# A change to a kernel

A Trainium2 kernel in Tile for eight cores. Each change is traced through the code before it is run; then its result is given, and at the end why.

## The inputs

From the reference program:

~~~python
kernel_name = 'mk_adj_preln_d1_adj_r2_a94aad'
_drawn_inputs = setup_float32
def setup_float32(seed: int=0):
    np.random.seed(seed)
    _w = jnp.asarray
    def _rec_inputs():
        import jax
        import jax.numpy as jnp
        _gk = jax.random.key(0)
        x = 7.22e-05 + 1 * jax.random.normal(jax.random.fold_in(_gk, 1), (8, 1024, 512), jnp.float32)
        _a = jax.random.bernoulli(jax.random.fold_in(_gk, 2), 0.015625, (8, 1024, 1024))
        _a = jnp.logical_or(_a, jnp.swapaxes(_a, -1, -2))
        _a = jnp.logical_or(_a, jnp.eye(1024, dtype=bool))
        _af = _a.astype(jnp.float32)
        _af = _af * jax.random.uniform(jax.random.fold_in(_gk, 3), (8, 1024, 1024), jnp.float32, 0.05, 4.42607)
        adj = _af
        return (x, adj)
    x, adj = _rec_inputs()
    def _L0_gnn_setup():
        import jax, jax.numpy as jnp
        import numpy as np
        NUM_HEADS = 16
        key = jax.random.key(0)
        ks = jax.random.split(key, 7)
        B, N, D = (16, 256, 512)
        return {'x': jax.random.normal(ks[0], (B, N, D), dtype=jnp.float32), 'spatial_encoding': jax.random.normal(ks[1], (B, N, N), dtype=jnp.float32), 'edge_encoding': jax.random.normal(ks[2], (B, N, N), dtype=jnp.float32), 'Wq': jax.random.normal(ks[3], (D, D), dtype=jnp.float32) * D ** (-0.5), 'Wk': jax.random.normal(ks[4], (D, D), dtype=jnp.float32) * D ** (-0.5), 'Wv': jax.random.normal(ks[5], (D, D), dtype=jnp.float32) * D ** (-0.5), 'Wo': jax.random.normal(ks[6], (D, D), dtype=jnp.float32) * D ** (-0.5)}
    _L0_gnn_all = _L0_gnn_setup()
    _L0_gnn_in = {k: v for k, v in _L0_gnn_all.items() if k in ('Wq', 'Wk', 'Wv', 'Wo')}
    del _L0_gnn_all
    return {'x': x, 'adj': adj, 'L0_gnn_Wq': _L0_gnn_in['Wq'], 'L0_gnn_Wk': _L0_gnn_in['Wk'], 'L0_gnn_Wv': _L0_gnn_in['Wv'], 'L0_gnn_Wo': _L0_gnn_in['Wo']}
def setup_float32(seed=0):
    import zlib
    import numpy as np
    out = dict(_drawn_inputs(seed))
    spreads = {}
    factors = {'L0_gnn_Wq': 3.331, 'L0_gnn_Wk': 3.282}
    for name, (base, spread) in spreads.items():
        noise = np.random.default_rng([zlib.crc32(name.encode()), seed]).standard_normal(out[name].shape)
        drawn = base * np.exp(spread * noise) if base else spread * noise
        out[name] = jnp.asarray(drawn.astype(out[name].dtype))
    for name, factor in factors.items():
        out[name] = (out[name] * factor).astype(out[name].dtype)
    return out
def setup_inputs():
    return {k: jnp.asarray(v).astype(jnp.bfloat16) for k, v in setup_float32(0).items()}
~~~

## The kernel

This version passes the check below.

~~~python
from concourse import mybir
import concourse.bass as bass
import concourse.masks as masks
BF = mybir.dt.bfloat16
F32 = mybir.dt.float32
ACTF = mybir.ActivationFunctionType
ALU = mybir.AluOpType
ET_ = mybir.EngineType
N, D, H, HD = 1024, 512, 16, 32
NT = N // 128
KT = D // 128
HG = 4
CH = 256
NCH = N // CH
SCALE = D ** -0.5
EPS = 1e-5
LAG = 5
FIRST_AV = 10
TAIL = 12
ADJ_AT = (16, 20, 24, 28, 32, 36, 40, 44)
ADJ_MAX, REC_MIN, REC_MAX = 16.0, 1e-30, 1e13
OPEN_AT = 50
def input_shard_spec():
    ax = ("core_a", "core_b", "hbm")
    return {"x": (ax, None, None), "adj": (ax, None, None)}
def kernel(tc, ins, outs):
    nc = tc.nc
    x, adj = ins["x"], ins["adj"]
    out = outs[0]
    with (
        tc.sbuf_pool(name="const", bufs=1) as cp,
        tc.psum_pool(name="ps_s", bufs=2) as ps_s,
        tc.psum_pool(name="ps_a", bufs=1) as ps_a,
        tc.psum_pool(name="ps_m", bufs=1) as ps_m,
    ):
        xs = cp.tile([128, NT, D], BF, name="xs")
        xr = x[0].rearrange("(t p) d -> p t d", p=128)
        wall = cp.tile([128, 4, KT, D], BF, name="wall")
        wraw = {nm: wall[:, i] for i, nm in enumerate(("Wk", "Wq", "Wv", "Wo"))}
        wr = {nm: ins["L0_gnn_" + nm][:, :].rearrange("(t p) d -> p t d", p=128) for nm in wraw}
        adjs = cp.tile([128, NT, N], BF, name="adjs")
        ar = adj[0].rearrange("(t p) m -> p t m", p=128)
        for i in range(2):
            nc.sync.dma_start(out=xs[:, 2 * i:2 * i + 2, :], in_=xr[:, 2 * i:2 * i + 2, :])
        for nm in ("Wk", "Wq"):
            nc.sync.dma_start(out=wraw[nm][:, 0, :], in_=wr[nm][:, 0, :])
        nc.sync.dma_start(out=xs[:, 4:8, :], in_=xr[:, 4:8, :])
        nc.sync.dma_start(out=wraw["Wv"], in_=wr["Wv"])
        nc.sync.dma_start(out=adjs[:, 0:2, :], in_=ar[:, 0:2, :])
        nc.sync.dma_start(out=adjs[:, 2:4, :], in_=ar[:, 2:4, :])
        for nm in ("Wk", "Wq"):
            nc.sync.dma_start(out=wraw[nm][:, 1:4, :], in_=wr[nm][:, 1:4, :])
        for c in (2, 3):
            nc.sync.dma_start(out=adjs[:, 2 * c:2 * c + 2, :], in_=ar[:, 2 * c:2 * c + 2, :])
        nc.sync.dma_start(out=wraw["Wo"], in_=wr["Wo"])
        warm = cp.tile([128, 512], BF, name="warm")
        nc.gpsimd.memset(warm[:], 0.0)
        ident = cp.tile([128, 128], BF, name="ident")
        masks.make_identity(nc, ident[:])
        Vx = [cp.tile([128, H, HD + 1], BF, name=f"V{t}") for t in range(NT)]
        for t in range(NT):
            nc.gpsimd.memset(Vx[t][:, :, HD:HD + 1], 1.0)
        hT = [[cp.tile([128, 2, 512], BF, name=f"hT{h}{k}") for k in range(2)] for h in range(2)]
        hn = [cp.tile([128, D], BF, name=f"hn{t}") for t in range(NT)]
        wkq = [cp.tile([128, 2, KT, 128], BF, name=f"wkq{g}") for g in range(HG)]
        wT = {nm: cp.tile([128, KT, D], BF, name="T" + nm) for nm in ("Wv", "Wo")}
        qT = [cp.tile([128, N], BF, name=f"qT{g}") for g in range(HG)]
        kT = [cp.tile([128, N], BF, name=f"kT{g}") for g in range(HG)]
        ET = [cp.tile([128, NT, CH], BF, name=f"ET{c}") for c in range(NCH)]
        recs = cp.tile([128, NT, H], F32, name="recs")
        good = cp.tile([128, NT * H + NT], BF, name="good")
        ones = cp.tile([128, 16], BF, name="ones")
        nc.gpsimd.memset(ones[:], 1.0)
        flag_all = cp.tile([1, 8, 16], F32, name="flag_all")
        flag_i = cp.tile([1, 1], mybir.dt.int32, name="flag_i")
        with (
            tc.sbuf_pool(name="work", bufs=2) as wp,
            tc.sbuf_pool(name="pp", bufs=12) as pp,
            tc.manual_schedule(engines={ET_.PE, ET_.Activation, ET_.DVE, ET_.Pool, ET_.SP}),
        ):
            def dummy(n, pool=None, name="misc"):
                p = (pool or ps_m).tile([128, 512], F32, name=name)
                for i in range(n):
                    nc.tensor.matmul(p[:], warm[:, 0:128], warm[:], start=True, stop=True, skip_group_check=True)
            sts = [cp.tile([128, 4, 6], F32, name=f"st{hf}") for hf in range(2)]
            def bn(t):
                nc.vector.bn_stats(sts[t // 4][:, t % 4, :], xs[:, t, :])
            def ln_stats(hf):
                ts = range(hf * 4, hf * 4 + 4)
                st = sts[hf]
                mv = wp.tile([128, 4, 2], F32, name="mv")
                for j, t in enumerate(ts):
                    nc.vector.bn_aggr(mv[:, j, :], st[:, j, :])
                ve = wp.tile([128, 4], F32, name="ve")
                nc.vector.tensor_scalar(ve[:], mv[:, :, 1], EPS, None, op0=ALU.add)
                sd = wp.tile([128, 4], F32, name="sd")
                nc.scalar.activation(sd[:], ve[:], ACTF.Sqrt)
                rs = wp.tile([128, 4], F32, name="rs")
                nc.vector.reciprocal(rs[:], sd[:])
                return mv, rs
            def ln_norm(hf, mv, rs, on_act, on_pool):
                nb = wp.tile([128, 4], F32, name="nb")
                nc.vector.scalar_tensor_tensor(nb[:], mv[:, :, 0], -1.0, rs[:], op0=ALU.mult, op1=ALU.mult)
                for j in range(4):
                    t = hf * 4 + j
                    if j in on_act:
                        nc.scalar.activation(hn[t][:], xs[:, t, :], ACTF.Identity, bias=nb[:, j:j + 1],
                                             scale=rs[:, j:j + 1])
                    else:
                        eng = nc.gpsimd if j in on_pool else nc.vector
                        eng.tensor_scalar(hn[t][:], xs[:, t, :], rs[:, j:j + 1], nb[:, j:j + 1],
                                          op0=ALU.mult, op1=ALU.add)
            def trans_h(hf, evac1):
                ps = [ps_m.tile([128, 2, 512], BF, name="misc"), ps_a.tile([128, 2, 512], BF, name="po")]
                for j in range(4):
                    for kt in range(KT):
                        nc.tensor.transpose(ps[kt // 2][:, kt % 2, j * 128:(j + 1) * 128],
                                            hn[hf * 4 + j][:, kt * 128:(kt + 1) * 128], ident[:])
                nc.vector.tensor_scalar(hT[hf][0][:], ps[0][:], 0.0, None, op0=ALU.max)
                evac1(hT[hf][1][:], ps[1][:])
            def relu_act(o, i):
                nc.scalar.activation(o, i, ACTF.Relu)
            def relu_dve(o, i):
                nc.vector.tensor_scalar(o, i, 0.0, None, op0=ALU.max)
            bank = {"pool": (ps_m, "misc")}
            done = {(0, 0, 0), (1, 0, 0)}
            def bank_tile(shape, dt):
                pool, name = bank["pool"]
                return pool.tile(shape, dt, name=name)
            def job_kq(g, copy=nc.vector.tensor_copy):
                p = {}
                def step(i):
                    if i == 0:
                        p[0] = bank_tile([128, 2, KT, 128], BF)
                    nm = ("Wk", "Wq")[i]
                    for kt in range(KT):
                        nc.tensor.transpose(p[0][:, i, kt, :], wraw[nm][:, g, kt * 128:(kt + 1) * 128], ident[:])
                    if i == 1:
                        copy(wkq[g][:], p[0][:])
                return [lambda i=i: step(i) for i in range(2)]
            def job_trans(nm, kh, copy=nc.vector.tensor_copy):
                p = {}
                def step(k2):
                    if k2 == 0:
                        p[0] = bank_tile([128, 2, 512], BF)
                    kt = kh * 2 + k2
                    for ot in range(KT):
                        nc.tensor.transpose(p[0][:, k2, ot * 128:(ot + 1) * 128],
                                            wraw[nm][:, ot, kt * 128:(kt + 1) * 128], ident[:])
                    if k2 == 1:
                        copy(wT[nm][:, kh * 2:kh * 2 + 2, :], p[0][:])
                return [lambda i=i: step(i) for i in range(2)]
            def job_proj(which, g, hf):
                p = {}
                dst = (kT, qT)[which]
                def step(kt):
                    if kt == 0:
                        p[0] = bank_tile([128, 512], F32)
                    nc.tensor.matmul(p[0][:], wkq[g][:, which, kt, :], hT[hf][kt // 2][:, kt % 2, :],
                                     start=kt == 0, stop=kt == KT - 1)
                    if kt == KT - 1:
                        nc.vector.tensor_copy(dst[g][:, hf * 512:(hf + 1) * 512], p[0][:])
                        done.add((which, g, hf))
                return [lambda i=i: step(i) for i in range(KT)]
            def job_v(t):
                p = {}
                def step(kt):
                    if kt == 0:
                        p[0] = bank_tile([128, H, HD], F32)
                    nc.tensor.matmul(p[0][:], hT[t // 4][kt // 2][:, kt % 2, (t % 4) * 128:(t % 4 + 1) * 128],
                                     wT["Wv"][:, kt, :], start=kt == 0, stop=kt == KT - 1)
                    if kt == KT - 1:
                        nc.vector.tensor_copy(Vx[t][:, :, 0:HD], p[0][:])
                        done.add(("v", t))
                return [lambda i=i: step(i) for i in range(KT)]
            def make_E(c):
                p = ps_s.tile([128, NT, CH], BF, name="s")
                for mt in range(NT):
                    for j in range(2):
                        nc.tensor.transpose(p[:, mt, j * 128:(j + 1) * 128],
                                            adjs[:, 2 * c + j, mt * 128:(mt + 1) * 128], ident[:])
                nc.scalar.activation(ET[c][:], p[:], ACTF.Exp, scale=2.0)
            def run(job):
                for s in job:
                    s()
            bank["pool"] = (ps_s, "s")
            dummy(8)
            for t in range(4):
                bn(t)
            mv0, rs0 = ln_stats(0)
            run(job_kq(0, copy=nc.scalar.copy))
            ln_norm(0, mv0, rs0, (2,), (3,))
            bn(4)
            bn(5)
            dummy(3, ps_s, "s")
            trans_h(0, relu_act)
            run(job_trans("Wv", 0, nc.scalar.copy))
            bn(6)
            bn(7)
            pk = ps_m.tile([128, 512], F32, name="misc")
            pq = ps_a.tile([128, 512], F32, name="po")
            for w, p in ((0, pk), (1, pq)):
                for kt in range(KT):
                    nc.tensor.matmul(p[:], wkq[0][:, w, kt, :], hT[0][kt // 2][:, kt % 2, :],
                                     start=kt == 0, stop=kt == KT - 1)
            mv1, rs1 = ln_stats(1)
            nc.scalar.copy(qT[0][:, 0:512], pq[:])
            nc.vector.tensor_copy(kT[0][:, 0:512], pk[:])
            ln_norm(1, mv1, rs1, (), (3,))
            BLK = [(0, 256), (256, 256), (512, 256), (768, 256), (768, 128), (896, 128)]
            phases = ([(c, 0) for c in range(NCH)] + [(c, g) for g in range(1, HG) for c in (0, 1)]
                      + [(c, g) for c in (2, 4, 5) for g in range(1, HG)])
            tiles = [(c, g, tp, h) for c, g in phases for tp in range(NT * BLK[c][1] // 512) for h in range(4)]
            units = [tiles[i:i + 3] for i in range(0, len(tiles), 3)]
            NU = len(units)
            fill = []
            fill.append([2, job_proj(0, 0, 1)])
            fill += [[4, job_trans("Wv", 1)]]
            for t, d in zip(range(NT), (8, 9, 9, 10, 11, 12, 12, 13)):
                fill.append([d, job_v(t)])
                if t == 4:
                    fill.append([10, job_proj(1, 0, 1)])
            for g in range(1, HG):
                d = 20 + 10 * (g - 1)
                fill += [[d, job_kq(g)], [d, job_proj(0, g, 0)], [d, job_proj(1, g, 0)], [d, job_proj(0, g, 1)]]
            fill += [[46, job_trans("Wo", 0)], [46, job_trans("Wo", 1)]]
            for g in range(1, HG):
                fill.append([47 + 5 * g, job_proj(1, g, 1)])
            E_AT = {1: 0, 5: 1, 10: 2, 15: 3}
            state = {"P": {}, "po": None, "oT": {}, "frac": 0.0}
            def geom(c, tp):
                n0, w = BLK[c]
                nk = 512 // w
                return n0, w, [tp * nk + k for k in range(nk)]
            def do_S(u):
                needed = {k for c, g, tp, h in units[u] for m in geom(c, tp)[2]
                          for k in ((0, g, m // 4), (1, g, BLK[c][0] // 512))}
                while not needed <= done:
                    one_step(u, True)
                ps = ps_s.tile([128, 3, 512], F32, name="s")
                n = len(units[u])
                for k in range(4):
                    for j, (c, g, tp, h) in enumerate(units[u]):
                        n0, w, mts = geom(c, tp)
                        if k >= len(mts):
                            continue
                        mt = mts[k]
                        nc.tensor.matmul(ps[:, j, k * w:(k + 1) * w],
                                         kT[g][h * 32:(h + 1) * 32, mt * 128:(mt + 1) * 128],
                                         qT[g][h * 32:(h + 1) * 32, n0:n0 + w],
                                         start=k == 0, stop=k == len(mts) - 1, skip_group_check=True)
                P = pp.tile([128, 3, 512], BF, name="P")
                nc.scalar.activation(P[:, 0:n], ps[:, 0:n], ACTF.Exp, scale=SCALE)
                state["P"][u] = P
            def do_mult(u):
                P = state["P"][u]
                eng = nc.gpsimd if (u % 4 == 3 and u < NU - TAIL) else nc.vector
                j = 0
                while j < len(units[u]):
                    c, g, tp, h = units[u][j]
                    e = j
                    while e < len(units[u]) and units[u][e][:3] == (c, g, tp):
                        e += 1
                    n0, w, mts = geom(c, tp)
                    eb = ET[n0 // CH][:, mts[0]:mts[-1] + 1, n0 % CH:n0 % CH + w]
                    Pv = P[:, j:e].rearrange("p j (k n) -> p j k n", n=w)
                    if e - j > 1:
                        eng.tensor_tensor(Pv, Pv, eb.unsqueeze(1).to_broadcast([128, e - j, len(mts), w]),
                                          op=ALU.mult)
                    else:
                        eng.tensor_tensor(Pv[:, 0], Pv[:, 0], eb, op=ALU.mult)
                    j = e
            av = [(u, j) for u in range(NU) for j in range(len(units[u]))]
            def do_AV(it):
                left = 4
                while av and left and max(av[0][0] + (LAG if av[0][0] < NU - TAIL else 2), FIRST_AV) <= it:
                    u, j = av[0]
                    c, g, tp, h = units[u][j]
                    n0, w, mts = geom(c, tp)
                    if not {("v", m) for m in mts} <= done:
                        break
                    av.pop(0)
                    left -= 1
                    P = state["P"][u]
                    if tp == 0 and h == 0:
                        state["po"] = ps_a.tile([128, w // 128, 4, HD + 1], F32, name="po")
                    po = state["po"]
                    for k, mt in enumerate(mts):
                        for nt in range(w // 128):
                            nc.tensor.matmul(po[:, nt, h, :], P[:, j, k * w + nt * 128:k * w + nt * 128 + 128],
                                             Vx[mt][:, g * 4 + h, :],
                                             start=(mt == 0 and h == 0 and nt == 0),
                                             stop=(mt == NT - 1 and h == 3 and nt == w // 128 - 1),
                                             skip_group_check=True)
                    if mts[-1] == NT - 1 and h == 3:
                        end_phase(c, g)
                        break
            def end_phase(c, g):
                print("DBG end", c, g, state["it"], "fill", len(fill), [(j[0], len(j[1])) for j in fill[:6]])
                po = state["po"]
                ntn = BLK[c][1] // 128
                t0 = BLK[c][0] // 128
                rec = recs[:, t0:t0 + ntn, g * 4:g * 4 + 4]
                nc.vector.reciprocal(rec, po[:, :, :, HD])
                on = wp.tile([128, ntn, 4, HD], BF, name=f"on{ntn}")
                nc.vector.tensor_tensor(on[:], po[:, :, :, 0:HD],
                                        rec.unsqueeze(3).to_broadcast([128, ntn, 4, HD]), op=ALU.mult)
                add_job(1, 1, [lambda: phase_T(c, g, on)])
            later = []
            def add_job(wait, slack, job):
                later.append((state["it"] + wait, [state["it"] + wait + slack, job]))
            def release(it, force=False):
                for item in list(later):
                    if item[0] <= it or force:
                        later.remove(item)
                        at = 1 if fill and len(fill[0]) == 3 else 0
                        while at < len(fill) and fill[at][0] <= item[1][0]:
                            at += 1
                        fill.insert(at, item[1])
            oTt = [cp.tile([128, HG, 128], BF, name=f"oT{t}") for t in range(NT)]
            def phase_T(c, g, on):
                n0, w = BLK[c]
                ntn = w // 128
                p = bank_tile([128, ntn, 128], BF)
                for nt in range(ntn):
                    nc.tensor.transpose(p[:, nt, :], on[:, nt].rearrange("p h d -> p (h d)"), ident[:])
                for nt in range(ntn):
                    nc.vector.tensor_copy(oTt[n0 // 128 + nt][:, g, :], p[:, nt, :])
                if g == HG - 1 and c < len(BLK) - 1:
                    y = wp.tile([128, ntn, D], BF, name=f"y{ntn}")
                    for nt in range(ntn):
                        add_job(1, 2 + nt, job_out(c, nt, ntn, y))
            def job_out(c, nt, ntn, y):
                p = {}
                t = BLK[c][0] // 128 + nt
                def step(g):
                    if g == 0:
                        p[0] = bank_tile([128, 512], F32)
                    nc.tensor.matmul(p[0][:], oTt[t][:, g, :], wT["Wo"][:, g, :], start=g == 0, stop=g == HG - 1)
                    if g == HG - 1:
                        nc.vector.tensor_tensor(y[:, nt, :], p[0][:], xs[:, t, :], op=ALU.add)
                        if nt == ntn - 1:
                            sends.append((state["it"] + 1, c, y))
                return [lambda i=i: step(i) for i in range(HG)]
            def last_out(gs):
                t = NT - 1
                if gs[0] == 0:
                    state["fin"] = ps_s.tile([128, 512], F32, name="s")
                    nc.tensor.matmul(state["fin"][:], ident[:], xs[:, t, :], start=True, stop=False)
                for g in gs:
                    nc.tensor.matmul(state["fin"][:], oTt[t][:, g, :], wT["Wo"][:, g, :], start=False,
                                     stop=g == HG - 1)
                if gs[-1] == HG - 1:
                    y = wp.tile([128, 1, D], BF, name="y1")
                    nc.scalar.copy(y[:, 0, :], state["fin"][:])
                    exchange(len(BLK) - 1, y)
            sends = []
            land2 = cp.tile([128, 8, 2, D], BF, name="land2")
            adjv = adjs[:].rearrange("p t (h d) -> p t h d", h=2)
            wallv = wall[:].rearrange("p w (a t) d -> p (w a) t d", t=2)
            wallo = wall[:].rearrange("p w (a t) d -> p (w a) t d", t=1)
            slots_of = {0: adjv, 1: wallv, 2: land2[:], 4: wallo[:, 0:8], 5: wallo[:, 8:16]}
            outs_of = {0: adjs[:], 1: wall[:], 2: land2[:], 4: wall[:, 0:2], 5: wall[:, 2:4]}
            sem_of = {0: 0, 1: 1, 2: 2, 4: 0, 5: 1}
            state["cc"] = None
            def adj_step(i):
                u16 = mybir.dt.uint16
                f = land2[:].rearrange("p r t d -> p (r t d)").rearrange("p (t m) -> p t m", t=NT)
                if i < 4:
                    b = f[:, 2 * i:2 * i + 2, :]
                    nc.vector.tensor_scalar(b.bitcast(u16), adjs[:, 2 * i:2 * i + 2, :].bitcast(u16), 0x7FFF, None,
                                            op0=ALU.bitwise_and)
                    nc.vector.tensor_tensor(b[:, :, 0:512], b[:, :, 0:512], b[:, :, 512:1024], op=ALU.max)
                elif i < 6:
                    b = f[:, 4 * (i - 4):4 * (i - 4) + 4, :]
                    nc.vector.tensor_tensor(b[:, :, 0:256], b[:, :, 0:256], b[:, :, 256:512], op=ALU.max)
                elif i == 6:
                    for w in (128, 64):
                        nc.vector.tensor_tensor(f[:, :, 0:w], f[:, :, 0:w], f[:, :, w:2 * w], op=ALU.max)
                else:
                    am = wp.tile([128, NT], F32, name="am")
                    nc.vector.tensor_reduce(am[:], f[:, :, 0:64], axis=mybir.AxisListType.X, op=ALU.max)
                    le = wp.tile([128, NT], F32, name="le")
                    nc.vector.tensor_scalar(le[:], am[:], ADJ_MAX, None, op0=ALU.is_le)
                    nc.vector.scalar_tensor_tensor(good[:, NT * H:], am[:], 0.0, le[:], op0=ALU.is_gt, op1=ALU.mult)
            def flag():
                rf = recs[:].rearrange("p t h -> p (t h)")
                le = wp.tile([128, NT * H], F32, name="rle")
                nc.vector.tensor_scalar(le[:], rf, REC_MAX, None, op0=ALU.is_le)
                nc.vector.scalar_tensor_tensor(good[:, 0:NT * H], rf, REC_MIN, le[:], op0=ALU.is_ge, op1=ALU.mult)
                gm = wp.tile([128, 1], BF, name="gm")
                nc.vector.tensor_reduce(gm[:], good[:], axis=mybir.AxisListType.X, op=ALU.min)
                p = ps_m.tile([1, 16], F32, name="misc")
                nc.tensor.matmul(p[:], gm[:], ones[:], start=True, stop=True)
                mine = wp.tile([1, 16], F32, name="flag")
                nc.vector.tensor_scalar(mine[:], p[:], 127.5, None, op0=ALU.is_lt)
                cc = state["h"]
                inc = cc.remote_dma_broadcast_einops(flag_all[:], mine[:], remote_sem=cc.sems[2],
                                                     repeat="R p f -> S p R f")
                cc.wait_inc(cc.sems[2], inc, acquire=[flag_all[:]])
                nc.vector.tensor_reduce(flag_i[:], flag_all[:, :, 0], axis=mybir.AxisListType.X, op=ALU.max)
            def open_cc(blocks):
                if state["cc"]:
                    state["cc"].__exit__(None, None, None)
                state["cc"] = tc.collective(replica_groups=[list(range(8))],
                                            shared_outs=[outs_of[c] for c in blocks] + [flag_all[:]] * (len(blocks) == 2),
                                            sems=3)
                state["h"] = state["cc"].__enter__()
            def exchange(c, y):
                print("DBG exch", c, state["it"], NU)
                n0, w = BLK[c]
                cc = state["h"]
                recv = cc.sems[sem_of[c]]
                slots = slots_of[c]
                inc = cc.remote_dma_broadcast_einops(slots, y[:], remote_sem=recv, repeat="R p t d -> S p R t d")
                cc.wait_inc(recv, inc, acquire=[outs_of[c]])
                for r in range(8):
                    nc.sync.dma_start(out=out[r, n0:n0 + w].rearrange("(t p) d -> p t d", p=128), in_=slots[:, r])
                if c == 2:
                    open_cc((4, 5))
            banks = [(ps_m, "misc"), (ps_a, "po")]
            ended = {"misc": -1, "po": -1}
            def pick_bank(it):
                for b in banks[:2 if it < FIRST_AV - 1 else 1]:
                    if ended[b[1]] < it:
                        return b
                return None
            def one_step(it, force=False):
                job = fill[0]
                if len(job) == 2:
                    b = pick_bank(it) or (banks[0] if force else None)
                    if b is None:
                        return False
                    bank["pool"] = b
                    job.append(b[1])
                s = job[1].pop(0)
                if not job[1]:
                    fill.pop(0)
                    ended[job[2]] = it
                s()
                return True
            def run_fill(it):
                need, total = 0.0, 0
                for job in fill:
                    total += len(job[1])
                    need = max(need, total / max(1, job[0] - it))
                state["frac"] = min(state["frac"] + need, 4 if it < 12 else 2 if need < 2.3 else 3)
                while state["frac"] >= 1 and fill:
                    if not one_step(it):
                        break
                    state["frac"] -= 1
                if not fill:
                    state["frac"] = 0.0
            it = 0
            while it < NU or av or fill or later:
                state["it"] = it
                if it < NU:
                    do_S(it)
                if it == 1:
                    trans_h(1, relu_dve)
                if it in E_AT:
                    make_E(E_AT[it])
                do_AV(it)
                if it == NU:
                    last_out([0, 1])
                if it == OPEN_AT:
                    open_cc((0, 1, 2))
                if 0 < it <= NU:
                    release(it)
                    run_fill(it)
                elif it:
                    release(it, True)
                    while fill:
                        one_step(it, True)
                        release(it, True)
                for item in list(sends):
                    if item[0] <= it or it >= NU:
                        sends.remove(item)
                        exchange(*item[1:])
                if 0 < it <= NU:
                    do_mult(it - 1)
                if it in ADJ_AT:
                    adj_step(ADJ_AT.index(it))
                it += 1
            last_out([2, 3])
            flag()
            state["cc"].__exit__(None, None, None)
        fl = nc.values_load(flag_i[0:1, 0:1], min_val=0, max_val=1)
        with tc.If(fl != 0):
            exact(tc, x, ar, out, xs, qT, kT, Vx, wT["Wo"], ident, adjs, ps_s, ps_a, ps_m)
def exact(tc, x, ar, out, xs, qT, kT, Vx, woT, ident, land, ps_s, ps_a, ps_m):
    nc = tc.nc
    AX = mybir.AxisListType.X
    with tc.sbuf_pool(name="slow", bufs=2) as sp, tc.sbuf_pool(name="slow1", bufs=1) as sp1:
        y = sp1.tile([128, NT, D], BF, name="y")
        for t in range(NT):
            a2 = sp.tile([128, N], BF, name="a2")
            nc.sync.dma_start(out=a2[:], in_=ar[:, t, :])
            nc.vector.tensor_scalar(a2[:], a2[:], 2.0, None, op0=ALU.mult)
            on = sp.tile([128, H, HD], BF, name="on")
            for h in range(H):
                g, r = h // 4, (h % 4) * 32
                s = ps_s.tile([128, 2, 512], F32, name="s")
                for j in range(2):
                    nc.tensor.matmul(s[:, j], qT[g][r:r + 32, t * 128:(t + 1) * 128],
                                     kT[g][r:r + 32, j * 512:(j + 1) * 512], start=True, stop=True)
                a = sp.tile([128, N], F32, name="a")
                nc.vector.scalar_tensor_tensor(a[:], s[:].rearrange("p j n -> p (j n)"), SCALE, a2[:],
                                               op0=ALU.mult, op1=ALU.add)
                st = sp.tile([128, 6], F32, name="st")
                nc.vector.tensor_reduce(st[:, 0:1], a[:], axis=AX, op=ALU.max)
                nc.vector.tensor_reduce(st[:, 1:2], a[:], axis=AX, op=ALU.min)
                nc.vector.scalar_tensor_tensor(st[:, 2:3], st[:, 1:2], -1.0, st[:, 0:1], op0=ALU.mult, op1=ALU.max)
                nc.vector.tensor_scalar(st[:, 3:4], st[:, 0:1], -1.0, None, op0=ALU.mult)
                P = sp.tile([128, N], BF, name="P")
                nc.scalar.activation(P[:], a[:], ACTF.Exp, bias=st[:, 3:4], accum_out=st[:, 4:5])
                nc.vector.reciprocal(st[:, 5:6], st[:, 4:5])
                nc.vector.scalar_tensor_tensor(st[:, 5:6], st[:, 2:3], 0.0, st[:, 5:6], op0=ALU.is_gt, op1=ALU.mult)
                pt = ps_m.tile([128, NT, 128], BF, name="misc")
                for mt in range(NT):
                    nc.tensor.transpose(pt[:, mt, :], P[:, mt * 128:(mt + 1) * 128], ident[:])
                PT = sp.tile([128, NT, 128], BF, name="PT")
                nc.vector.tensor_copy(PT[:], pt[:])
                o = ps_a.tile([128, HD], F32, name="po")
                for mt in range(NT):
                    nc.tensor.matmul(o[:], PT[:, mt, :], Vx[mt][:, h, 0:HD], start=mt == 0, stop=mt == NT - 1)
                nc.vector.tensor_scalar(on[:, h, :], o[:], st[:, 5:6], None, op0=ALU.mult)
            ot = ps_m.tile([128, HG, 128], BF, name="misc")
            for g in range(HG):
                nc.tensor.transpose(ot[:, g, :], on[:, 4 * g:4 * g + 4, :].rearrange("p h d -> p (h d)"), ident[:])
            oT = sp.tile([128, HG, 128], BF, name="oT")
            nc.vector.tensor_copy(oT[:], ot[:])
            w = ps_a.tile([128, D], F32, name="po")
            for g in range(HG):
                nc.tensor.matmul(w[:], oT[:, g, :], woT[:, g, :], start=g == 0, stop=g == HG - 1)
            nc.vector.tensor_tensor(y[:, t, :], w[:], xs[:, t, :], op=ALU.add)
        slots = land[:].rearrange("p t (h d) -> p t h d", h=2)
        for c in range(NCH):
            with tc.collective(replica_groups=[list(range(8))], shared_outs=[land[:]], sems=1) as cc:
                inc = cc.remote_dma_broadcast_einops(slots, y[:, 2 * c:2 * c + 2, :], remote_sem=cc.sems[0],
                                                     repeat="R p t d -> S p R t d")
                cc.wait_inc(cc.sems[0], inc, acquire=[land[:]])
            for r in range(8):
                nc.sync.dma_start(out=out[r, c * CH:(c + 1) * CH].rearrange("(t p) d -> p t d", p=128),
                                  in_=slots[:, r])
~~~

## The check

Each version is built for the chip and then run in the instruction-level simulator with its race detector on. The run must end, and the outputs must be finite and agree with the reference within bounds. A version can fail by a data race, a semaphore race, a deadlock, NaN or inf, wrong values, a read of memory that it has not written, or a refusal by the build. The simulator fills memory that was never written with NaN and refuses most reads of bytes that still belong to an earlier tile. Tile gives a tile its slot at its first write; tiles of one tag take their slots in the order in which the code first writes them, while other ready work may be reordered; a deadlock over slots is found when the kernel is built.

## Change 1, to the kernel above

~~~diff
--- before.py
+++ after.py
@@ -15,11 +15,12 @@
 SCALE = D ** -0.5
 EPS = 1e-5
 LAG = 5
-FIRST_AV = 10
+FIRST_AV = 7
 TAIL = 12
+SLACK, URGENT = 0.35, 1.2
 ADJ_AT = (16, 20, 24, 28, 32, 36, 40, 44)
 ADJ_MAX, REC_MIN, REC_MAX = 16.0, 1e-30, 1e13
-OPEN_AT = 50
+OPEN_AT = 44
 def input_shard_spec():
     ax = ("core_a", "core_b", "hbm")
     return {"x": (ax, None, None), "adj": (ax, None, None)}
@@ -57,9 +58,10 @@
         nc.gpsimd.memset(warm[:], 0.0)
         ident = cp.tile([128, 128], BF, name="ident")
         masks.make_identity(nc, ident[:])
-        Vx = [cp.tile([128, H, HD + 1], BF, name=f"V{t}") for t in range(NT)]
-        for t in range(NT):
-            nc.gpsimd.memset(Vx[t][:, :, HD:HD + 1], 1.0)
+        Vx = [[cp.tile([128, 4, 4, HD + 1], BF, name=f"V{g}{q}") for q in range(2)] for g in range(HG)]
+        for g in range(HG):
+            for q in range(2):
+                nc.gpsimd.memset(Vx[g][q][:, :, :, HD:HD + 1], 1.0)
         hT = [[cp.tile([128, 2, 512], BF, name=f"hT{h}{k}") for k in range(2)] for h in range(2)]
         hn = [cp.tile([128, D], BF, name=f"hn{t}") for t in range(NT)]
         wkq = [cp.tile([128, 2, KT, 128], BF, name=f"wkq{g}") for g in range(HG)]
@@ -75,7 +77,7 @@
         flag_i = cp.tile([1, 1], mybir.dt.int32, name="flag_i")
         with (
             tc.sbuf_pool(name="work", bufs=2) as wp,
-            tc.sbuf_pool(name="pp", bufs=12) as pp,
+            tc.sbuf_pool(name="pp", bufs=9) as pp,
             tc.manual_schedule(engines={ET_.PE, ET_.Activation, ET_.DVE, ET_.Pool, ET_.SP}),
         ):
             def dummy(n, pool=None, name="misc"):
@@ -149,6 +151,7 @@
                                             wraw[nm][:, ot, kt * 128:(kt + 1) * 128], ident[:])
                     if k2 == 1:
                         copy(wT[nm][:, kh * 2:kh * 2 + 2, :], p[0][:])
+                        done.add((nm, kh))
                 return [lambda i=i: step(i) for i in range(2)]
             def job_proj(which, g, hf):
                 p = {}
@@ -162,17 +165,20 @@
                         nc.vector.tensor_copy(dst[g][:, hf * 512:(hf + 1) * 512], p[0][:])
                         done.add((which, g, hf))
                 return [lambda i=i: step(i) for i in range(KT)]
-            def job_v(t):
+            def job_v(g, q):
                 p = {}
-                def step(kt):
-                    if kt == 0:
-                        p[0] = bank_tile([128, H, HD], F32)
-                    nc.tensor.matmul(p[0][:], hT[t // 4][kt // 2][:, kt % 2, (t % 4) * 128:(t % 4 + 1) * 128],
-                                     wT["Wv"][:, kt, :], start=kt == 0, stop=kt == KT - 1)
-                    if kt == KT - 1:
-                        nc.vector.tensor_copy(Vx[t][:, :, 0:HD], p[0][:])
-                        done.add(("v", t))
-                return [lambda i=i: step(i) for i in range(KT)]
+                def step(j):
+                    if j == 0:
+                        p[0] = bank_tile([128, 4, 4, HD], F32)
+                    for kt in range(KT):
+                        nc.tensor.matmul(p[0][:, j], hT[q][kt // 2][:, kt % 2, j * 128:(j + 1) * 128],
+                                         wT["Wv"][:, kt, g * 128:(g + 1) * 128],
+                                         start=j == 0 and kt == 0, stop=j == 3 and kt == KT - 1,
+                                         skip_group_check=True)
+                    if j == 3:
+                        nc.vector.tensor_copy(Vx[g][q][:, :, :, 0:HD], p[0][:])
+                        done.add(("v", g, q))
+                return [lambda i=i: step(i) for i in range(4)]
             def make_E(c):
                 p = ps_s.tile([128, NT, CH], BF, name="s")
                 for mt in range(NT):
@@ -208,26 +214,21 @@
             nc.vector.tensor_copy(kT[0][:, 0:512], pk[:])
             ln_norm(1, mv1, rs1, (), (3,))
             BLK = [(0, 256), (256, 256), (512, 256), (768, 256), (768, 128), (896, 128)]
-            phases = ([(c, 0) for c in range(NCH)] + [(c, g) for g in range(1, HG) for c in (0, 1)]
-                      + [(c, g) for c in (2, 4, 5) for g in range(1, HG)])
+            phases = ([(c, 0) for c in (0, 1, 2, 3)]
+                      + [(0, 1), (1, 1), (0, 2), (1, 2), (0, 3), (2, 1), (1, 3), (2, 2), (2, 3)]
+                      + [(c, g) for c in (4, 5) for g in range(1, HG)])
             tiles = [(c, g, tp, h) for c, g in phases for tp in range(NT * BLK[c][1] // 512) for h in range(4)]
             units = [tiles[i:i + 3] for i in range(0, len(tiles), 3)]
             NU = len(units)
-            fill = []
-            fill.append([2, job_proj(0, 0, 1)])
-            fill += [[4, job_trans("Wv", 1)]]
-            for t, d in zip(range(NT), (8, 9, 9, 10, 11, 12, 12, 13)):
-                fill.append([d, job_v(t)])
-                if t == 4:
-                    fill.append([10, job_proj(1, 0, 1)])
-            for g in range(1, HG):
-                d = 20 + 10 * (g - 1)
-                fill += [[d, job_kq(g)], [d, job_proj(0, g, 0)], [d, job_proj(1, g, 0)], [d, job_proj(0, g, 1)]]
-            fill += [[46, job_trans("Wo", 0)], [46, job_trans("Wo", 1)]]
-            for g in range(1, HG):
-                fill.append([47 + 5 * g, job_proj(1, g, 1)])
+            fill = [[2, job_proj(0, 0, 1)], [5, job_trans("Wv", 1)], [6, job_v(0, 0)], [8, job_v(0, 1)],
+                    [10, job_proj(1, 0, 1)]]
+            for g, d in ((1, 20), (2, 31), (3, 41)):
+                fill += [[d, job_kq(g)], [d, job_proj(0, g, 0)], [d, job_proj(1, g, 0)], [d, job_proj(0, g, 1)],
+                         [d + 4, job_v(g, 0)], [d + 5, job_v(g, 1)]]
+            fill += [[47, job_proj(1, 1, 1)], [48, job_trans("Wo", 0)], [48, job_trans("Wo", 1)]]
+            fill += [[57, job_proj(1, 2, 1)], [63, job_proj(1, 3, 1)]]
             E_AT = {1: 0, 5: 1, 10: 2, 15: 3}
-            state = {"P": {}, "po": None, "oT": {}, "frac": 0.0}
+            state = {"P": {}, "po": None, "oT": {}, "lag": 0.0, "nav": 0}
             def geom(c, tp):
                 n0, w = BLK[c]
                 nk = 512 // w
@@ -273,14 +274,16 @@
             av = [(u, j) for u in range(NU) for j in range(len(units[u]))]
             def do_AV(it):
                 left = 4
+                state["nav"] = 0
                 while av and left and max(av[0][0] + (LAG if av[0][0] < NU - TAIL else 2), FIRST_AV) <= it:
                     u, j = av[0]
                     c, g, tp, h = units[u][j]
                     n0, w, mts = geom(c, tp)
-                    if not {("v", m) for m in mts} <= done:
+                    if not {("v", g, m // 4) for m in mts} <= done:
                         break
                     av.pop(0)
                     left -= 1
+                    state["nav"] += 1
                     P = state["P"][u]
                     if tp == 0 and h == 0:
                         state["po"] = ps_a.tile([128, w // 128, 4, HD + 1], F32, name="po")
@@ -288,7 +291,7 @@
                     for k, mt in enumerate(mts):
                         for nt in range(w // 128):
                             nc.tensor.matmul(po[:, nt, h, :], P[:, j, k * w + nt * 128:k * w + nt * 128 + 128],
-                                             Vx[mt][:, g * 4 + h, :],
+                                             Vx[g][mt // 4][:, mt % 4, h, :],
                                              start=(mt == 0 and h == 0 and nt == 0),
                                              stop=(mt == NT - 1 and h == 3 and nt == w // 128 - 1),
                                              skip_group_check=True)
@@ -326,6 +329,7 @@
                     nc.tensor.transpose(p[:, nt, :], on[:, nt].rearrange("p h d -> p (h d)"), ident[:])
                 for nt in range(ntn):
                     nc.vector.tensor_copy(oTt[n0 // 128 + nt][:, g, :], p[:, nt, :])
+                done.add((c, g))
                 if g == HG - 1 and c < len(BLK) - 1:
                     y = wp.tile([128, ntn, D], BF, name=f"y{ntn}")
                     for nt in range(ntn):
@@ -440,17 +444,13 @@
                 s()
                 return True
             def run_fill(it):
-                need, total = 0.0, 0
-                for job in fill:
-                    total += len(job[1])
-                    need = max(need, total / max(1, job[0] - it))
-                state["frac"] = min(state["frac"] + need, 4 if it < 12 else 2 if need < 2.3 else 3)
-                while state["frac"] >= 1 and fill:
+                budget = 1.33 + (1.76 if it in E_AT else 0.0)
+                used = state["lag"] + 0.38 + 0.2 * state["nav"] + (0.9 if it in E_AT else 0.0)
+                while fill and used + 0.22 <= budget + (SLACK if fill[0][0] > it + 2 else URGENT if it < NU - 8 else 9):
                     if not one_step(it):
                         break
-                    state["frac"] -= 1
-                if not fill:
-                    state["frac"] = 0.0
+                    used += 0.22
+                state["lag"] = max(0.0, used - budget)
             it = 0
             while it < NU or av or fill or later:
                 state["it"] = it
@@ -461,9 +461,9 @@
                 if it in E_AT:
                     make_E(E_AT[it])
                 do_AV(it)
-                if it == NU:
+                if it >= NU and "fin" not in state and (len(BLK) - 1, 1) in done:
                     last_out([0, 1])
-                if it == OPEN_AT:
+                if it >= OPEN_AT and not state["cc"] and {("Wo", 0), ("Wo", 1)} <= done:
                     open_cc((0, 1, 2))
                 if 0 < it <= NU:
                     release(it)
@@ -482,7 +482,7 @@
                 if it in ADJ_AT:
                     adj_step(ADJ_AT.index(it))
                 it += 1
-            last_out([2, 3])
+            last_out([2, 3] if 'fin' in state else [0, 1, 2, 3])
             flag()
             state["cc"].__exit__(None, None, None)
         fl = nc.values_load(flag_i[0:1, 0:1], min_val=0, max_val=1)
@@ -523,7 +523,7 @@
                 nc.vector.tensor_copy(PT[:], pt[:])
                 o = ps_a.tile([128, HD], F32, name="po")
                 for mt in range(NT):
-                    nc.tensor.matmul(o[:], PT[:, mt, :], Vx[mt][:, h, 0:HD], start=mt == 0, stop=mt == NT - 1)
+                    nc.tensor.matmul(o[:], PT[:, mt, :], Vx[h // 4][mt // 4][:, mt % 4, h % 4, 0:HD], start=mt == 0, stop=mt == NT - 1)
                 nc.vector.tensor_scalar(on[:, h, :], o[:], st[:, 5:6], None, op0=ALU.mult)
             ot = ps_m.tile([128, HG, 128], BF, name="misc")
             for g in range(HG):
~~~

### Trace

1. The hunks, in order.
 - Constants: `FIRST_AV` 10→7, new `SLACK`/`URGENT`, `OPEN_AT` 50→44.
 - `Vx` becomes `[g][q]` tiles [128,4,4,33], with ones memsets.
 - `pp` bufs 12→9.
 - `job_trans` adds `(nm, kh)` to `done`.
 - `job_v(g, q)` fills one 512-column fp32 bank in four steps.
 - `phases`, `fill` and `state` are rewritten.
 - `do_AV` gets a new readiness key, `nav`, and new `Vx` indices.
 - `phase_T` adds `(c, g)` to `done`.
 - `run_fill` uses a budget.
 - `last_out` and `open_cc` are conditional; `exact` reindexes `Vx`.

2. `job_v`: is the accumulation right? The tile [128,4,4,32] fp32 is 2048 bytes, one bank. `start=j == 0 and kt == 0` clears the bank's bits once. For j=1..3 the first matmul has no start and meets clear bits on its own 128 columns, so it overwrites; kt=1..3 add. This is the Trainium skill's PSUM idiom of `first_mm` only on the first matmul, with disjoint columns. Column slice `g*128` is heads 4g..4g+3, and stationary slice j of `hT[q]` is token tile 4q+j. The copy writes `Vx[g][q][:, :, :, 0:HD]`; memset wrote column 32. The AV read `Vx[g][mt // 4][:, mt % 4, h, :]` and the `exact` read name the same bytes. Closed.

3. Bank "po" is lent to jobs while `it < FIRST_AV - 1`, that is it<6, and AV first writes "po" at it=7. Could a job still be open there? By hand:
 - it=1: budget 3.09, used 1.28; proj(0,0,1) takes 4 steps in misc, trans Wv1 takes 2 in po; then both banks have ended=1 and it stops, lag 0.
 - it=2: used 0.38, limit 1.68; v(0,0) takes 4 in misc, v(0,1) one in po; used 1.48, lag 0.15.
 - it=3: v(0,1) takes 3 more and ends po; proj(1,0,1) takes 2 in misc; lag 0.30.
 - it=4: its last 2, then kq(1)'s 2 in po; lag 0.23.
 - it=5 (E): used 1.51, limit 3.44; proj(0,1,0) 4 in misc, proj(1,1,0) 4 in po, used 3.27, both ended.
 - it=6: misc only.

 No job holds po at it=7, and both group-0 V tiles exist. `job_v` follows trans Wv1 and `trans_h(1)` in order. Closed.

4. `pp` with 9 slots: could exp(u) wait for an AV that PE reaches too late? At `it`, units up to it-5 are eligible, 3(it-4) tiles, at most 4 taken. it=7: 4 of 9; it=8: 8; it=9: 12; it=10: 16; it=12: 24 of 24; it=15: stops at 32, a phase end; it=16: 36 of 36. At it=26 the break stops at 64 of 66, and it=28 catches up at 72. So P lives about 5 to 8 units, and P[u-9] is finished before P[u]. If V(g) is late, `nav` falls to 0 and the budget allows about 4 steps per trip, so V catches up. Even then, exp(u) blocks PE only at S(u+2), two trips later. The tail uses lag 2. This closes.

5. V deadlines under the new phases. v(1) follows it=6 directly; AV needs it near it=27. v(2) is 35/36, needed near 37; v(3) is 45/46, needed near 47–48. proj(1,1,1) stands behind v(3), and unit 48 (phase (2,1)) forces it, hence also v(3). q and k are forced in `do_S` by `while not needed <= done`. For c=2, `BLK[c][0] // 512` is 1, which demands (1,g,1). Closed.

6. `open_cc` earlier: peers may write `adjs`, `wall` and `land2` after it. Late users: `adj_step(7)` at it=44 reads `land2`, and in that iteration `open_cc` is written before `adj_step`. Is Wo done before it=44? From it=7 to it=43 the budget is 37×1.33+3.52=52.73; used is 14.06 base, 1.8 for E, about 23.4 for 117 AV tiles. What remains is 13.47, less lag 0.11, plus slack 0.35: 13.7, or 62 steps. Needed through Wo: v(1) 8, two groups of 22, proj(1,1,1) 4, Wo 4, making 60, plus at least six one-step `phase_T` jobs, 66. Near it=43 the Wo head has deadline 48 > 45, so only SLACK applies. Forced steps at unit 42 reach at most proj(1,3,0), 20 steps short of Wo's end. The opening thus falls at it≥45, after the last `land2` scratch read. The margin is small but the count holds.

7. Other readers of the shared buffers: every kq, Wv and Wo transpose reading `wall` stands before Wo's end in `fill`, since `release` inserts without reordering. `adjs` was last read by `make_E` at 15 and `adj_step(3)` at 28. `job_out` for block 0 has a deadline past 48, so it sits behind Wo; its send comes an iteration later, after the opening. `state["h"]` exists by then.

8. Exchange order. (0,3), (1,3), (2,3) are phases 8, 10, 12, so blocks 0 and 1 are sent before block 2, whose exchange opens (4,5). (4,3) and (5,3) follow, and `job_out` entries stay sorted by deadline. Closed.

9. `on` slots: from it=78 the limit is 9, yet `pick_bank` starts one misc job per trip. Phases of 8 tiles end about every two trips, each adding one `phase_T`; the two block-2 outs interleave. phase_T(4,1) goes near it=79, before on(4,3) near 81. PE would block only at the phase after that. This closes.

10. `last_out([0, 1])` needs (5,1): `oTt[7][:, 0]` comes from phase (3,0), slice 1 from (5,1). `fin` takes a `ps_s` slot after the last S was issued. If skipped, the final call passes all four. The tuples in `done` differ in length or first item, so no collision arises. Sends after NU leave in their own iteration.

11. Forecast: no failure found. The riskiest new access is the remote write into `land2` against `adj_step(7)`, closed by `{("Wo", 0), ("Wo", 1)} <= done`, which the step count places after it=44. The po loan before it=6 comes next. Residual risk lies in the hand-counted fill schedule.

Verdict before the run: it passes the check (chance of passing: 83 in 100).

### Result

The version passed the check.

## Why change 1 passed

A near version deadlocked:

~~~text
concourse.bass_interp.DeadlockException: Deadlock detected!
Tile on1_2825 (needed by I-2826, InstTensorTensor from kernel.py::309) is waiting for a slot of tag 'on1' (without tag= or offset=, a tile's tag is its name) of pool 'work' (bufs=2); all of that tag's slots are held by on1_2680, on1_2755.
Tile po_2846 (needed by I-2847, InstMatmult from kernel.py::293) is waiting for a slot of tag 'po' (without tag= or offset=, a tile's tag is its name) of pool 'ps_a' (bufs=1); all of that tag's slots are held by po_2773.
If the tiles on a line above must be live at the same time, raise bufs= for their tag or give some of them another tag.
[cut]
~~~

From that version to this one:

~~~diff
--- before.py
+++ after.py
@@ -18,5 +18,5 @@
 FIRST_AV = 7
 TAIL = 12
-SLACK = 0.35
+SLACK, URGENT = 0.35, 1.2
 ADJ_AT = (16, 20, 24, 28, 32, 36, 40, 44)
 ADJ_MAX, REC_MIN, REC_MAX = 16.0, 1e-30, 1e13
@@ -330,4 +330,5 @@
                 for nt in range(ntn):
                     nc.vector.tensor_copy(oTt[n0 // 128 + nt][:, g, :], p[:, nt, :])
+                done.add((c, g))
                 if g == HG - 1 and c < len(BLK) - 1:
                     y = wp.tile([128, ntn, D], BF, name=f"y{ntn}")
@@ -446,5 +447,5 @@
                 budget = 1.33 + (1.76 if it in E_AT else 0.0)
                 used = state["lag"] + 0.38 + 0.2 * state["nav"] + (0.9 if it in E_AT else 0.0)
-                while fill and used + 0.22 <= budget + SLACK:
+                while fill and used + 0.22 <= budget + (SLACK if fill[0][0] > it + 2 else URGENT if it < NU - 8 else 9):
                     if not one_step(it):
                         break
@@ -461,5 +462,5 @@
                     make_E(E_AT[it])
                 do_AV(it)
-                if it == NU:
+                if it >= NU and "fin" not in state and (len(BLK) - 1, 1) in done:
                     last_out([0, 1])
                 if it >= OPEN_AT and not state["cc"] and {("Wo", 0), ("Wo", 1)} <= done:
@@ -482,5 +483,5 @@
                     adj_step(ADJ_AT.index(it))
                 it += 1
-            last_out([2, 3])
+            last_out([2, 3] if 'fin' in state else [0, 1, 2, 3])
             flag()
             state["cc"].__exit__(None, None, None)
~~~

The place closest to breaking is the tail. The last six phases each write an `on1` tile and the tag has two slots. `on1` is freed by the transposes in `phase_T`, a fill job on PE; `po` has one slot and is freed by the DVE multiply that writes `on1`. The engines run under `tc.manual_schedule`, so two `phase_T` jobs still unissued when a third phase's multiply and the following phase's first matmul are written ahead of them close a cycle.

The near version shows it. The multiply for on1_2825 waits while on1_2680 and on1_2755 are held. The next phase's matmul, for po_2846, waits for po_2773, the tile that multiply reads. The transposes of the two held tiles stand behind that matmul on PE. The message does not name phases, but a recount of the trips gives (4,2), (4,3), (5,1) and then (5,2): `phase_T` of (4,1) goes at it=79, the second block-2 `job_out` then holds the head of `fill` until it=83, and the first matmul of (5,2) is written at it=84, before `phase_T` of (4,2). Counting tiles and instructions over those trips reproduces the message's numbers from on1_2680 to po_2846.

There every job had `budget + SLACK`, 1.68. With four AV tiles a trip starts at 0.38 + 0.8 = 1.18, so two steps fit and lag becomes 0.29. The next trip starts at 1.47, and 1.69 exceeds 1.68, so none fits. The trips it=80 and it=81 are of this kind, and such trips starve fill.

Here a head due within two trips gets `URGENT`, 2.53 in all, and once `it` reaches `NU - 8` = 78 gets 9 above the budget. The due `phase_T` is then issued in time. The slot rule comes from the message, the starvation from the code.

On a chip. No chip run of this version is shown, and a pass in the simulator leaves that open.

The trace in hindsight. The forecast was right. Step 9 decided it: it named the `on` slots, the raised limit and PE blocking at the phase after the third tile.

Step 6 is false in "117 AV tiles": the break at tile 112 falls at it=42, so 116 are done through it=43. Its "62 steps" becomes 63 (13.91 / 0.22), still below the 66 needed.

Step 9 is false in "from it=78 the limit is 9": 9 is added to the budget, giving 10.33, and only for a head due within two trips.

The pass settles the doubts on the tail slots and the early po loan; the `land2` order also met no reported race. Step 9 is also off in "near it=79": in this version the first block-2 `job_out`, due at 78, gets `URGENT` and ends at it=76, so `phase_T` of (4,1) goes at it=77. Its 81 for on(4,3) holds.

To carry over. When a change paces deferred jobs by a budget, check in the tail that each job freeing a slot is issued before the engine it runs on reaches work that needs that slot, directly or through another engine.
